# Mixer state sums held in one PSUM tensor, gather order in its first batch, and a rebuilt routing, gather and store pipeline in the last feed-forward stage

A Trainium2 kernel in raw Bass, reviewed for correctness before it was run.

## The reference

~~~python
import numpy as np
import jax
import jax.numpy as jnp
def _softmax(x, axis=-1):
    return jax.nn.softmax(x, axis=axis)
def _gelu(x):
    return jax.nn.gelu(x, approximate=True)
def _silu(x):
    return jax.nn.silu(x)
def _sigmoid(x):
    return jax.nn.sigmoid(x)
def _layernorm(x, axis=-1, eps=1e-05):
    m = jnp.mean(x, axis=axis, keepdims=True)
    v = jnp.var(x, axis=axis, keepdims=True)
    return (x - m) / jnp.sqrt(v + eps)
def _scatter_add(tgt, idx, src, axis=0):
    return tgt.at[idx].add(src)
def _segment_sum(src, seg, n):
    return jax.ops.segment_sum(src, seg, n)
kernel_name = 'mk_macaron_d1_jaxref_r4_932f1e'
def setup_inputs(seed: int=0):
    np.random.seed(seed)
    _w = jnp.asarray
    def _L0_attn_setup():
        import jax, jax.numpy as jnp
        from jax import lax
        import numpy as np
        INPUT_DIM, STATE_DIM, CONV_K, EXPAND = (256, 16, 4, 2)
        INNER = INPUT_DIM * EXPAND
        BATCH, SEQ = (2, 512)
        key = jax.random.key(seed)
        ks = jax.random.split(key, 6)
        x = jax.random.normal(ks[0], (BATCH, SEQ, INPUT_DIM), jnp.float32)
        W_in = jax.random.normal(ks[1], (2 * INNER, INPUT_DIM), jnp.float32) * 0.02
        conv_w = jax.random.normal(ks[2], (INNER, 1, CONV_K), jnp.float32) * 0.1
        conv_b = jnp.zeros((INNER,), jnp.float32)
        A_log = jax.random.normal(ks[3], (INNER, STATE_DIM), jnp.float32)
        D = jnp.ones((INNER,), jnp.float32)
        W_out = jax.random.normal(ks[4], (INPUT_DIM, INNER), jnp.float32) * 0.02
        return {'x': x, 'W_in': W_in, 'conv_w': conv_w, 'conv_b': conv_b, 'A_log': A_log, 'D': D, 'W_out': W_out}
    _L0_attn_in = _L0_attn_setup()
    def _L0_ffn_setup():
        import jax, jax.numpy as jnp
        import numpy as np
        SINKHORN_ITERS = 8
        TEMPERATURE = 1.0
        EPS = 1e-06
        def sinkhorn(t):
            t = jnp.log(jnp.clip(t, EPS)) / TEMPERATURE
            for _ in range(SINKHORN_ITERS):
                t = t - jax.nn.logsumexp(t, axis=-2, keepdims=True)
                t = t - jax.nn.logsumexp(t, axis=-1, keepdims=True)
            return jnp.exp(t)
        key = jax.random.key(seed)
        k1, k2, k3 = jax.random.split(key, 3)
        B, N, D, E = (4, 1024, 256, 8)
        x = jax.random.normal(k1, (B, N, D), dtype=jnp.float32)
        gate_w = jax.random.normal(k2, (D, E), dtype=jnp.float32) * D ** (-0.5)
        experts = jax.random.normal(k3, (E, D, D), dtype=jnp.float32) * D ** (-0.5)
        return {'x': x, 'gate_w': gate_w, 'experts': experts}
    _L0_ffn_in = _L0_ffn_setup()
    _d = {'L0_attn_x': _L0_attn_in['x'], 'L0_attn_W_in': _L0_attn_in['W_in'], 'L0_attn_conv_w': _L0_attn_in['conv_w'], 'L0_attn_conv_b': _L0_attn_in['conv_b'], 'L0_attn_A_log': _L0_attn_in['A_log'], 'L0_attn_D': _L0_attn_in['D'], 'L0_attn_W_out': _L0_attn_in['W_out'], 'L0_ffn_gate_w': _L0_ffn_in['gate_w'], 'L0_ffn_experts': _L0_ffn_in['experts']}
    _x0 = _d['L0_attn_x']
    _d['L0_attn_x'] = jax.random.normal(jax.random.fold_in(jax.random.key(seed), 1), (8, 2048, 256), dtype=_x0.dtype)
    del _x0
    return _d
def reference(L0_attn_x, L0_attn_W_in, L0_attn_conv_w, L0_attn_conv_b, L0_attn_A_log, L0_attn_D, L0_attn_W_out, L0_ffn_gate_w, L0_ffn_experts):
    def _L0_attn_ref(x, W_in, conv_w, conv_b, A_log, D, W_out):
        import jax, jax.numpy as jnp
        from jax import lax
        import numpy as np
        INPUT_DIM, STATE_DIM, CONV_K, EXPAND = (256, 16, 4, 2)
        INNER = INPUT_DIM * EXPAND
        BATCH, SEQ = (2, 512)
        b, s, _ = x.shape
        inner = W_in.shape[0] // 2
        K = conv_w.shape[-1]
        state = A_log.shape[1]
        xr = x @ W_in.T
        x_ssm, res = (xr[..., :inner], xr[..., inner:])
        xc = jnp.transpose(x_ssm, (0, 2, 1))
        xc = jnp.pad(xc, ((0, 0), (0, 0), (K - 1, 0)))
        xc = lax.conv_general_dilated(xc, conv_w, (1,), 'VALID', feature_group_count=inner, dimension_numbers=('NCH', 'OIH', 'NCH'))
        x_conv = jax.nn.silu(jnp.transpose(xc, (0, 2, 1)) + conv_b)
        delta = jax.nn.softplus(x_conv)
        A = -jnp.exp(A_log)
        A_d = jnp.exp(delta[..., None] * A)
        Bx = x_conv * x_conv
        def step(h, inp):
            a_t, bx_t, c_t = inp
            h = a_t * h + bx_t[..., None]
            y = c_t * jnp.sum(h, axis=-1)
            return (h, y)
        h0 = jnp.zeros((b, inner, state), x.dtype)
        _, ys = lax.scan(step, h0, (jnp.moveaxis(A_d, 1, 0), jnp.moveaxis(Bx, 1, 0), jnp.moveaxis(x_conv, 1, 0)))
        y_ssm = jnp.moveaxis(ys, 0, 1)
        y = y_ssm * jax.nn.silu(res) + D * x_conv
        return y @ W_out.T
    def _L0_ffn_ref(x, gate_w, experts):
        import jax, jax.numpy as jnp
        import numpy as np
        SINKHORN_ITERS = 8
        TEMPERATURE = 1.0
        EPS = 1e-06
        def sinkhorn(t):
            t = jnp.log(jnp.clip(t, EPS)) / TEMPERATURE
            for _ in range(SINKHORN_ITERS):
                t = t - jax.nn.logsumexp(t, axis=-2, keepdims=True)
                t = t - jax.nn.logsumexp(t, axis=-1, keepdims=True)
            return jnp.exp(t)
        B, N, D = x.shape
        E = gate_w.shape[-1]
        M = N // E
        gate_logits = jnp.einsum('bnd,de->bne', x, gate_w)
        competitive_gates = sinkhorn(gate_logits)
        vals, idx = jax.lax.top_k(jnp.swapaxes(competitive_gates, -1, -2), M)
        gate_values = jnp.swapaxes(vals, -1, -2)
        routed_indices = jnp.swapaxes(idx, -1, -2)
        b_idx = jnp.arange(B)[:, None, None]
        routed = x[b_idx, routed_indices]
        routed = jnp.transpose(routed, (2, 0, 1, 3))
        outputs = jnp.einsum('ebmd,edf->ebmf', routed, experts)
        outputs = outputs * jnp.transpose(gate_values, (2, 0, 1))[..., None]
        vals_bmed = jnp.transpose(outputs, (1, 2, 0, 3))
        routed_back = jnp.zeros_like(x).at[b_idx, routed_indices].set(vals_bmed)
        return routed_back
    x = L0_attn_x
    x = x + 0.5 * _L0_ffn_ref(_layernorm(x, axis=-1), L0_ffn_gate_w, L0_ffn_experts)
    x = x + _L0_attn_ref(_layernorm(x, axis=-1), L0_attn_W_in, L0_attn_conv_w, L0_attn_conv_b, L0_attn_A_log, L0_attn_D, L0_attn_W_out)
    x = x + 0.5 * _L0_ffn_ref(_layernorm(x, axis=-1), L0_ffn_gate_w, L0_ffn_experts)
    return x
_drawn_inputs = setup_inputs
def setup_inputs(seed=0):
    import zlib
    import numpy as np
    out = dict(_drawn_inputs(seed))
    spreads = {'L0_attn_conv_b': (0.0, 0.1), 'L0_attn_D': (1.0, 0.592)}
    factors = {'L0_attn_A_log': 7.58}
    for name, (base, spread) in spreads.items():
        noise = np.random.default_rng([zlib.crc32(name.encode()), seed]).standard_normal(out[name].shape)
        drawn = base * np.exp(spread * noise) if base else spread * noise
        out[name] = jnp.asarray(drawn.astype(out[name].dtype))
    for name, factor in factors.items():
        out[name] = (out[name] * factor).astype(out[name].dtype)
    return out
~~~

## The kernel before

This version passed the check below.

Parts that the change does not touch are left out, as marked.

~~~python
from contextlib import ExitStack
import numpy as np
import concourse.bass as bass
from concourse import mybir
ALU = mybir.AluOpType
ACT = mybir.ActivationFunctionType
F32 = mybir.dt.float32
BF16 = mybir.dt.bfloat16
I32 = mybir.dt.int32
U32 = mybir.dt.uint32
AX = mybir.AxisListType
P = 128
NB = 8
NT = 2048
D = 256
KD = D // P
T = NT // P
E = 8
M = NT // E
NH = M // P
SL = E * NH
R = NB * E
YR = E * (M + 1)
ITERS = 8
INNER = 512
J = INNER // P
N = 16
KC = 4
CH = 512
C = NT // CH
LN_EPS = 1e-5
CLIP = 1e-6
# ... lines 33 to 36 left out
def constants(nc, g, w, ctx):
    def sb(name, shape, dt=F32):
        return ctx.enter_context(nc.sbuf_tensor(name, shape, dt))
# ... lines 40 to 55 left out
    g.passed_dve, g.passed_pool, g.passed_sp = (
        ctx.enter_context(nc.semaphore(n)) for n in ("passed_dve", "passed_pool", "passed_sp"))
    g.loaded, g.gate_loaded = (ctx.enter_context(nc.semaphore(n)) for n in ("weights_loaded", "gate_loaded"))
    with ExitStack() as c2:
        zrow = c2.enter_context(nc.sbuf_tensor("zero_row", [E, D], F32))
        zeroed = ctx.enter_context(nc.semaphore("zeroed"))
        a_loaded = ctx.enter_context(nc.semaphore("a_log_loaded"))
        a_exp = ctx.enter_context(nc.semaphore("a_exp_done"))
        zero_stored = ctx.enter_context(nc.semaphore("zero_rows_stored"))
# ... lines 65 to 96 left out
def route(nc, g, x, tag):
    x_in = x.rearrange("b (p t) d -> b p t d", t=T)
    xn_out = g.normed.rearrange("(b p t) d -> b p t d", p=P, t=T)
    with ExitStack() as ctx:
        held = nc.snapshot_sems()
        rows = ctx.enter_context(nc.sbuf_tensor(f"gate_rows_{tag}", [P, NT // 2], F32))
# ... lines 103 to 108 left out
def gates_stage(nc, g, x_in, xn_out, rows, tag, ctx):
    def sb(name, shape, dt=F32):
        return ctx.enter_context(nc.sbuf_tensor(f"{name}_{tag}", shape, dt))
    def sem(name):
        return nc.alloc_semaphore(f"{name}_{tag}")
    U = 4
    NB4 = 4
    G2 = T // 2
    LAG = 2
    PARTS = 4
    TP = T // PARTS
# ... lines 120 to 129 left out
    ps_turn = [ctx.enter_context(nc.psum_tensor(f"ps_turn{i}_{tag}", [P, CH], F32)) for i in range(NB4)]
    ps_logit = [ctx.enter_context(nc.psum_tensor(f"ps_logit{i}_{tag}", [P, CH], F32)) for i in range(C)]
# ... lines 132 to 134 left out
    H = 2
    HB = NB // H
# ... lines 137 to 384 left out
def top_stage(nc, g, rows, tag, ctx):
    def sb(name, shape, dt=F32):
        return ctx.enter_context(nc.sbuf_tensor(f"{name}_{tag}", shape, dt))
    def sem(name):
        return nc.alloc_semaphore(f"{name}_{tag}")
# ... lines 390 to 396 left out
    ps_half = ctx.enter_context(nc.psum_tensor(f"ps_half_{tag}", [P, 2 * NH * P], F32))
# ... lines 398 to 403 left out
    ps_t = ctx.enter_context(nc.psum_tensor(f"ps_t_{tag}", [P, CH], F32))
    ps_v = ctx.enter_context(nc.psum_tensor(f"ps_v_{tag}", [P, CH], F32))
# ... lines 406 to 409 left out
    ps_mirror = ctx.enter_context(nc.psum_tensor(f"ps_mirror_{tag}", [P, 2 * M], F32))
    FINAL = (M.bit_length() - 1) % 2
# ... lines 412 to 528 left out
class RankTable:
    NU, GQ = 4, 8
    GROUPS = R * NH // 8
    def __init__(self, ints, floats, at_tile, at_part, key, won, ps, sem, tag):
        self.tile_i, self.part_i = ints
        self.tile_f, self.part_f = floats
# ... lines 535 to 537 left out
def split_tokens(nc, g, dve, k):
    tokens = g.slot_token[:].rearrange("p b s -> p (b s)")
    nc.vector.tensor_scalar(k.part_i, tokens, 4, P - 1, ALU.logical_shift_right, ALU.bitwise_and).then_inc(k.token_step, 1)
    nc.vector.tensor_scalar(k.tile_i, tokens, T - 1, None, ALU.bitwise_and).then_inc(k.token_step, 1)
    dve.wait_ge(k.token_step, 1)
    nc.vector.tensor_copy(k.part_f, k.part_i).then_inc(k.token_step, 1)
# ... lines 544 to 569 left out
def rank_tokens(nc, g, dve, k):
# ... lines 571 to 583 left out
    dve.wait_ge(k.key_step, 4)
    nc.vector.tensor_reduce(k.won, k.key.rearrange("p (b e) t -> p b t e", e=E), AX.X, ALU.max).then_inc(k.key_step, 1)
    dve.wait_ge(k.key_step, 5)
    nc.vector.tensor_copy(g.token_row[:], k.won).then_inc(k.ranked, 1)
def mixer(nc, g, x, ctx):
    def sb(name, shape, dt=F32):
        return ctx.enter_context(nc.sbuf_tensor(name, shape, dt))
    def sem(name):
        return nc.alloc_semaphore(name)
    def ps(name):
        return ctx.enter_context(nc.psum_tensor(name, [P, CH], F32))
    TH = T // 2
    NF, NC = 3, 4
    NS, NX, NY, NOUT = 6, 3, 2, 2
    LEAD = 7
    SKIP = 36
    FFN, FIRST_FFN = 41, 0
    FILL, READ, PICK = FFN, FFN + 7, FFN - 0
    SET = 35
    EARLY = (J * N - READ + 1) // 2 - 1
    BACK = 15
    JOIN = (BACK + TH + 1, BACK + T + 1)
    STATS = (27, 36)
    COPY_OUT, ADD_OUT = (9, 11, 12, 16, 17, 19, 22, 24), (7, 11, 13, 15, 15, 19, 23, 25)
    PUT_OUT = (1, 3, 5, 9, 11, 13, 15, 17)
    BEGIN = (7, 8, 8, 8)
    GATE, COMBINE = (3, 3, 4, 4), (6, 4, 6, 4)
    SILU = {9: ((0,), 1), 25: ((), 2), 35: ((1,), None), 40: ((2,), 3), 58: ((3,), 4)}
    STEP = {9: 1, 27: 2, 43: 3, 59: 4}
    SQUARE = 12
    SCALE = (29, 38)
    TURN = {31: (0, 1), 33: (2, 3), 37: (4, 5), 39: (6, 7)}
    TURNED = {36: (0, 1), 41: (2, 3), 43: (4, 5), 45: (6, 7)}
# ... lines 617 to 626 left out
    END = NB - 1
    END_PUT = {55: (0, 1, 2), 57: (3, 4), 59: (5, 6), 61: (7,)}
    END_COPY = {59: (0, 1), 61: (2,), 62: (3,), 63: (4, 5, 6, 7)}
    END_ADD = {61: 0, 63: 1}
# ... lines 631 to 633 left out
    expert = [sb(f"expert{i}", [P, KD, D]) for i in range(2)]
    slot_now = sb("slot_now", [P, SL], I32)
    gate_now = sb("gate_now", [P, SL])
    row_now = sb("row_now", [P, T], I32)
    stats = sb("m_stats", [P, T, 6])
    moments = sb("m_moments", [P, T, 2])
    rstd = sb("m_rstd", [P, T])
    shift = sb("m_shift", [P, T])
    eps = sb("m_eps", [P, 1])
    ps_sum = [ps(f"ps_states{c}") for c in range(C)]
    ps_proj = [ps(f"ps_proj{i}") for i in range(2)]
    def out_bank(r, last):
        return ps_rows[1 - r % 2 if last else 1]
    ps_rows = [ps(f"ps_rows{i}") for i in range(2)]
    decay_ready = sem("decay_ready")
    state_ready = sem("state_ready")
    pair_added = [sem(f"pair_added{i}") for i in range(NC)]
    pair_used, sum_opened, sum_begun = sem("pair_used"), sem("sum_opened"), sem("sum_begun")
    setup = sem("m_setup")
# ... lines 653 to 693 left out
    PICKED, ROUTED, BROUGHT, NORMED = 0, 2, 4, 0
    ON_ACT = T - 4
    AHEAD = 6
    GROUP = (0, 0, 1, 2, 3, 4, 6)
    none = g.ones[0:1, :].bitcast(BF16)
    GO = G2 // 1
# ... lines 700 to 703 left out
    WHEN = {
# ... lines 705 to 773 left out
    def _(sp):
        def load_expert(nb, e):
            sp.wait_ge(expert_done, count(nb * SL + (e - 2) * NH + NH if e >= 2 else nb * SL))
            sp.dma_start(expert[e % 2][:], g.experts[e].rearrange("(k p) f -> p k f", p=P)
                         ).then_inc(expert_in[e % 2], 16)
        def store_slots(nb, s):
            e, h = s // NH, s % NH
            sp.wait_ge(routed_scaled, nb * SL + s + 1)
            sp.dma_start(routed_v[e, 1 + h * P:1 + (h + 1) * P, :],
                         routed[s % NY][:]).then_inc(routed_out[s % NY], 16)
            if h == NH - 1 and e + 2 < E:
                load_expert(nb, e + 2)
        def store_x1(nb):
            for i in range(2):
                sp.wait_ge(x_in[i], nb * 16)
                sp.dma_start(x2_v[bass.ds(nb, 1), :, i * TH:(i + 1) * TH, :].rearrange("a p t d -> p (a t) d"),
                             x1[:, i * TH:(i + 1) * TH, :]).then_inc(x1_stored[i], 16)
        def body(b, first, more, last):
# ... lines 792 to 804 left out
            if more:
                for i in range(2):
                    sp.wait_ge(x_in[i], (b + 1) * 16)
                    sp.sem_inc(g.passed_sp, 1)
                for s in range(EARLY):
                    store_slots(b + 2, s)
        for e in range(E):
            sp.dma_start(early_expert(e), g.experts[e].rearrange("(k p) f -> p k f", p=P)).then_inc(early_expert_in, 16)
        for i in range(2):
            sp.dma_start(x1[:, i * TH:(i + 1) * TH, :], x_v[0, :, i * TH:(i + 1) * TH, :]).then_inc(early_x_in[i], 16)
        for s in range(SL):
            e, h = s // NH, s % NH
            sp.wait_ge(routed_scaled, s + 1)
            sp.dma_start(routed_v[e, 1 + h * P:1 + (h + 1) * P, :], early(ROUTED, s)).then_inc(routed_out[s % NY], 16)
        for i in range(2):
            sp.wait_ge(x1_joined, (i + 1) * TH)
# ... lines 821 to 826 left out
    def _(pool):
        def pick(nb, s):
            if s == 0:
                pool.wait_ge(now_set, nb * 2)
            pool.wait_ge(pick_turned, nb * SL + (s - NX + 1 if s >= NX else 0))
            pool.sem_inc(g.passed_pool, 1)
            nc.gpsimd.indirect_dma_start(
                out=picked[s % NX][:], out_offset=None, in_=g.normed,
                in_offset=bass.IndirectOffsetOnAxis(ap=slot_now[:, s:s + 1].bitcast(U32), axis=0)
            ).then_inc(picked_in[s % NX], 16)
        def bring_back(nb, t):
            if t == 0:
                pool.wait_ge(rows_set, nb)
                for i in range(NY):
                    pool.wait_ge(routed_out[i], (nb + 1) * 16 * (SL // NY))
                pool.wait_ge(x1_turned, nb * G2)
                pool.sem_inc(g.passed_pool, 1)
            if t == TH:
                pool.wait_ge(y_done, count((nb - 1) * J + 1))
                pool.sem_inc(g.passed_pool, 1)
            nc.gpsimd.indirect_dma_start(
                out=x1[:, t, :], out_offset=None, in_=g.routed[0],
                in_offset=bass.IndirectOffsetOnAxis(ap=row_now[:, t:t + 1].bitcast(U32), axis=0)
            ).then_inc(back_in[t // TH], 16)
        def add_x(nb, i):
            pool.wait_ge(back_in[i], nb * 16 * TH)
            pool.sem_inc(g.passed_pool, 1)
            nc.gpsimd.dma_start(out=x1[:, i * TH:(i + 1) * TH, :],
                                in_=x_v[bass.ds(nb, 1), :, i * TH:(i + 1) * TH, :].rearrange("a p t d -> p (a t) d"),
                                accum_op=ALU.add).then_inc(x_in[i], 16)
        def add_result(b, i):
            if i == 0:
# ... lines 859 to 862 left out
            nc.gpsimd.dma_start(out=x2_v[bass.ds(b, 1), :, 2 * i:2 * i + 2, :].rearrange("a p t d -> p (a t) d"),
                                in_=rows_out[i % NOUT][:], accum_op=ALU.add).then_inc(x2_added[i % NOUT], 16)
        def add_first_units(i):
            pool.wait_ge(x1_stored[0], NB * 16)
# ... lines 867 to 869 left out
            nc.gpsimd.dma_start(out=x2_v[END, :, i * TH:(i + 1) * TH, :], in_=x1[:, i * TH:(i + 1) * TH, :],
                                accum_op=ALU.add).then_inc(end_added[i], 16)
        def add_last_unit(i):
            pool.wait_ge(end_added[i // 2], 16)
            pool.wait_ge(end_copied, G2 + 2 * (i + 1))
            pool.sem_inc(g.passed_pool, 1)
            nc.gpsimd.dma_start(out=x2_v[END, :, 4 * i:4 * i + 4, :],
                                in_=delta[i // 2][:, i % 2 * 4 * D:(i % 2 + 1) * 4 * D].rearrange("p (t d) -> p t d", t=4),
                                accum_op=ALU.add).then_inc(end_out, 16)
        def add_step(b, j):
            pool.wait_ge(soft_done, b * J + j + 1)
            pool.sem_inc(g.passed_pool, 1)
            nc.gpsimd.dma_start(out=delta[j % 2][:], in_=xc_now[j], accum_op=ALU.add).then_inc(step_added[j % 2], 16)
        def body(b, first, more, last):
            if first:
                for s in range(NX + 4 - FIRST_FFN):
                    pick(b + 1, s)
            for q in range(1, J * N, 2):
                if not last or q < J * N - 1:
                    pool.wait_ge(state_ready, b * J * N + q + 1)
                    pool.sem_inc(g.passed_pool, 1)
                    nc.gpsimd.dma_start(out=state[held(q)][:], in_=state[held(q - 1)][:], accum_op=ALU.add
                                        ).then_inc(pair_landed(b, q // 2)[0], 16)
                if last and q in END_ADD:
                    add_first_units(END_ADD[q])
                for r in range(G2):
                    if not first and q == ADD_OUT[r]:
                        add_result(b - 1, r)
                unit = STEP.get(q)
                if unit and not (last and unit == J):
                    add_step(b + unit // J, unit % J)
                if last:
                    continue
# ... lines 903 to 919 left out
        for i in range(NY):
            pool.wait_ge(routed_out[i], 16 * (SL // NY))
        pool.wait_ge(table.ranked, 1)
        pool.sem_inc(g.passed_pool, 1)
        for t in range(T):
# ... lines 925 to 932 left out
    def _(dve):
        def set_slots(nb):
            for i in range(NX):
                dve.wait_ge(picked_in[i], (nb - 1) * 16 * len(range(i, SL, NX)))
            nc.vector.tensor_copy(slot_now[:], g.slot_token[:, bass.ds(nb, 1), :].rearrange("p a s -> p (a s)")).then_inc(now_set, 1)
            dve.wait_ge(routed_scaled, nb * SL)
            nc.vector.tensor_copy(gate_now[:], g.slot_gate[:, bass.ds(nb, 1), :].rearrange("p a s -> p (a s)")).then_inc(now_set, 1)
        def set_rows(nb):
            for i in range(2):
                dve.wait_ge(back_in[i], (nb - 1) * 16 * TH)
            nc.vector.tensor_copy(row_now[:], g.token_row[:, bass.ds(nb, 1), :].rearrange("p a s -> p (a s)")).then_inc(rows_set, 1)
        def measure(nb, t):
            if t % TH == 0:
                dve.wait_ge(x_in[t // TH], nb * 16)
            nc.vector.bn_stats(stats[:, t, :], x1[:, t, :]).then_inc(stats_done, 1)
        def aggregate(nb, i):
# ... lines 949 to 955 left out
            dve.wait_ge(moments_done, nb * T + (i + 1) * TH)
            nc.vector.scalar_tensor_tensor(shift[:, half], moments[:, half, 0], -1.0, rstd[:, half], ALU.mult, ALU.mult
                                           ).then_inc(shift_done, 1)
        def gate(b, j):
            u = b * J + j
            last = isinstance(b, int) and u == NB * J - 1
            if not last:
                dve.wait_ge(pair_used, sums_taken(b, (j + 1) * (N // 2) - 1))
            dve.wait_ge(res_gated, u + 1)
            for c in range(C):
                if last:
                    dve.wait_ge(end_summed, c + 1)
                s = slice(c * CH, (c + 1) * CH)
                nc.vector.tensor_tensor(gate_of[j][:, s], ps_sum[c][:], gate_of[j][:, s], ALU.mult).then_inc(gated, 1)
        def combine(b, j):
            u = b * J + j
            dve.wait_ge(gated, (u + 1) * C)
            if j == 0:
                dve.wait_ge(out_done, b * G2)
            nc.vector.scalar_tensor_tensor(y_now[j], gate_of[j][:], g.skip[:, j:j + 1], xc_now[j], ALU.add, ALU.mult
                                           ).then_inc(y_done, 1)
# ... lines 977 to 981 left out
        def body(b, first, more, last):
            if not last:
                set_rows(b + 1)
            for j in range(J):
                for n in range(N):
# ... lines 987 to 990 left out
                    nc.vector.tensor_tensor_scan(state[held(q)][:], state[held(q)][:], drive[j % 2][:], 0.0,
                                                 ALU.mult, ALU.add).then_inc(state_ready, 1)
                    if not first:
                        finish(b - 1, q)
# ... lines 995 to 1013 left out
        rank_tokens(nc, g, dve, table)
        dve.wait_ge(table.ranked, 1)
        nc.vector.memset(conv_in[:, 0:KC - 1], 0.0).then_inc(setup, 1)
        nc.vector.memset(eps[:], LN_EPS).then_inc(setup, 1)
# ... lines 1018 to 1021 left out
        def join(p):
# ... lines 1023 to 1027 left out
            at = 2 * p % TH * D
            nc.vector.tensor_tensor(rows, rows, state[BROUGHT + i][:, at:at + 2 * D], ALU.add).then_inc(x1_joined, 2)
        def measure_pair(p):
            dve.wait_ge(x1_joined, 2 * p + 2)
# ... lines 1032 to 1056 left out
        dve.wait_ge(soft_done, 1)
        nc.vector.tensor_tensor(delta[0][:], delta[0][:], xc_now[0], ALU.add).then_inc(early_step, 1)
        batches(dve, body)
        for q in range(COMBINE[J - 1] + 1):
            finish(NB - 1, q)
    @block.scalar
    def _(act):
        def read_bank(nb, s):
# ... lines 1065 to 1069 left out
            if s == 1:
                act.wait_ge(now_set, nb * 2)
            if s:
                act.wait_ge(routed_out[(s - 1) % NY], (nb * (SL // NY) + (s - 1) // NY) * 16)
                nc.scalar.activation(routed[(s - 1) % NY][:], ps_rows[0][:, CH - D:CH], ACT.Identity,
                                     scale=gate_now[:, s - 1:s]).then_inc(routed_scaled, 1)
        def deviation(nb, i):
            half = slice(i * TH, (i + 1) * TH)
            act.wait_ge(moments_done, nb * T + (i + 1) * TH)
            act.wait_ge(normed, count((nb - 2) * T + (i + 1) * TH))
            nc.scalar.activation(rstd[:, half], moments[:, half, 1], ACT.Ln, bias=eps[:, 0:1]).then_inc(log_done, 1)
            act.wait_ge(log_done, 2 * nb + i + 1)
            nc.scalar.activation(rstd[:, half], rstd[:, half], ACT.Exp, scale=-0.5).then_inc(rstd_done, 1)
        def normalise(nb, t):
# ... lines 1084 to 1086 left out
            nc.scalar.activation(x1[:, t, :], x1[:, t, :], ACT.Identity, bias=shift[:, t:t + 1], scale=rstd[:, t:t + 1]
                                 ).then_inc(normed, 1)
        def copy_turned(nb, i):
            act.wait_ge(x1_turned, nb * G2 + i + 1)
            nc.scalar.copy(x1t[:].rearrange("p k (n t) -> p t k n", t=T)[:, 2 * i:2 * i + 2],
                           ps_rows[i % 2][:].rearrange("p (t k n) -> p t k n", t=2, k=KD)).then_inc(x1t_copied, 1)
        def copy_ssm(b, j, c):
            u = b * J + j
            act.wait_ge(ssm_done, u * C + c + 1)
            if c == 0:
                act.wait_ge(conv_done, u * C)
            nc.scalar.copy(conv_in[:, KC - 1 + c * CH:KC - 1 + (c + 1) * CH], ps_proj[c % 2][:]).then_inc(ssm_copied, 1)
        def copy_conv(b, j, c):
            u = b * J + j
            act.wait_ge(conv_done, u * C + c + 1)
            if c == 0:
                act.wait_ge(decay_ready, count((u - 1) * N))
            nc.scalar.copy(delta[j % 2][:, c * CH:(c + 1) * CH], ps_proj[c % 2][:]).then_inc(conv_copied, 1)
        def copy_out(b, r, last):
            act.wait_ge(out_done, b * G2 + r + 1)
# ... lines 1107 to 1116 left out
        def begin_sum(b, j):
            act.wait_ge(*pair_landed(b, j * (N // 2)))
            for c in range(C):
                act.wait_ge(sum_opened, (b * J + j - 1) * C + c + 1)
                nc.scalar.copy(ps_sum[c][:], state[held(j * N + 1)][:, c * CH:(c + 1) * CH]).then_inc(sum_begun, 1)
        def copy_res(b, j, c):
            u = b * J + j
            act.wait_ge(res_done, u * C + c + 1)
            if c == 0:
                act.wait_ge(*((y_done, count(u - 1)) if j % 2 == 0 else (out_done, b * G2)))
            nc.scalar.copy(gate_of[j][:, c * CH:(c + 1) * CH], ps_proj[c % 2][:]).then_inc(res_copied, 1)
        def gate_res(b, j):
            u = b * J + j
            act.wait_ge(res_copied, (u + 1) * C)
            nc.scalar.activation(gate_of[j][:], gate_of[j][:], ACT.Silu).then_inc(res_gated, 1)
        def activate(b, j):
            u = b * J + j
# ... lines 1134 to 1151 left out
        def square(b, j):
            u = b * J + j
            act.wait_ge(xc_done, u)
            act.wait_ge(state_ready, count((u - 1) * N))
            nc.scalar.activation(drive[j % 2][:], xc_now[j], ACT.Square).then_inc(drive_done, 1)
        def decay(b, q, first):
# ... lines 1158 to 1274 left out
    def _(pe):
        def fill_bank(nb, s):
# ... lines 1277 to 1281 left out
            if s:
                e = (s - 1) // NH
                pe.wait_ge(expert_in[e % 2], ((nb - 1) * (E // 2) + e // 2 + 1) * 16)
                for k in range(KD):
                    mm = nc.tensor.matmul(ps_rows[0][:, CH - D:CH], picked_t[(s - 1) % 2][:, k, :], expert[e % 2][:, k, :],
                                          start=(k == 0), stop=(k == KD - 1))
                mm.then_inc(expert_done, 1)
            if s < SL:
                full = [len([v for v in range(SL) if v % NX == i]) for i in range(NX)]
                pe.wait_ge(picked_in[s % NX], ((nb - 1) * full[s % NX] + s // NX + 1) * 16)
                for k in range(KD):
                    mm = nc.tensor.transpose(ps_rows[0][:, k * P:(k + 1) * P], picked[s % NX][:, k * P:(k + 1) * P], g.ident[:])
                mm.then_inc(pick_turned, 1)
        def turn_x1(nb, i):
            pe.wait_ge(normed, (nb - 1) * T + 2 * i + 2)
            if i >= 2:
                pe.wait_ge(x1t_copied, count((nb - 1) * G2 + i - 1))
            elif i == 0:
                pe.wait_ge(routed_scaled, (nb + 1) * SL)
            else:
                pe.wait_ge(out_copied, count((nb - 1) * G2))
            for t in (2 * i, 2 * i + 1):
                for k in range(KD):
# ... lines 1305 to 1329 left out
        def add_state(q):
            pe.wait_ge(state_ready, END * J * N + q + 1)
            for c in range(C):
                mm = nc.tensor.matmul(ps_sum[c][:], g.ident[:], state[held(q)][:, c * CH:(c + 1) * CH],
                                      start=False, stop=(q == J * N - 1))
                if q == J * N - 1:
                    mm.then_inc(end_summed, 1)
        def project_end(k):
            if k == 0:
# ... lines 1339 to 1341 left out
            if k == G2:
                pe.wait_ge(y_done, END * J + 4)
            pe.wait_ge(end_copied, count(k - 1))
            r, units = k % G2, (range(J - 1) if k < G2 else (J - 1,))
            for t in (2 * r, 2 * r + 1):
# ... lines 1347 to 1351 left out
        def project_out(b, r, last):
            if r:
                pe.wait_ge(out_copied, b * G2 + (r - 1 if last else r))
            else:
                pe.wait_ge(y_done, (b + 1) * J)
                pe.wait_ge(x1t_copied, (NB - 1) * G2 if last else (b + 1) * G2)
            for t in (2 * r, 2 * r + 1):
                for j in range(J):
# ... lines 1360 to 1369 left out
        def body(b, first, more, last):
            for j in range(J):
                for n in range(1, N, 2):
                    q = j * N + n
                    opening = first and j == 0
                    if n == 1 and not opening:
                        for c in range(C):
                            pe.wait_ge(gated, (b * J + j - 1) * C + c + 1)
                            nc.tensor.matmul(ps_sum[c][:].rearrange("p (a n) -> p a n", a=2), none[:, 0:P],
                                             none.unsqueeze(1).to_broadcast([1, 2, 2 * P]), start=True, stop=False
# ... lines 1380 to 1413 left out
        for s in range(SL + 1):
            if s < SL:
                pe.wait_ge(early_pick_in[s // 2], 2 * 16)
                pe.wait_ge(pick_copied, count(s - 1))
                for k in range(KD):
                    mm = nc.tensor.transpose(ps_sum[s % 2][:, k * P:(k + 1) * P], early(PICKED, s)[:, k * P:(k + 1) * P], g.ident[:])
                mm.then_inc(pick_turned, 1)
            if s:
                e = (s - 1) // NH
                pe.wait_ge(pick_copied, s)
                pe.wait_ge(routed_scaled, count(s - 2))
                if s == 1:
                    pe.wait_ge(early_expert_in, E * 16)
# ... lines 1427 to 1455 left out
        for r in range(G2):
            project_end(G2 + r)
def ffn(nc, g, x, out, ctx):
    def sb(name, shape, dt=F32):
        return ctx.enter_context(nc.sbuf_tensor(name, shape, dt))
    def sem(name):
        return ctx.enter_context(nc.semaphore(name))
    def ps(name):
        return ctx.enter_context(nc.psum_tensor(name, [P, CH], F32))
    NX = NY = NK = 8
    NT4 = 4
    BRING, JOIN, LOAD = SL + 6, SL + 10, 3
    RANKED = 11
    expert = sb("f_expert", [P, E, KD, D])
    slot_now = [sb(f"f_slot_now{i}", [P, SL], I32) for i in range(2)]
    row_now = [sb(f"f_row_now{i}", [P, T], I32) for i in range(2)]
    picked = [sb(f"f_picked{i}", [P, D]) for i in range(NX)]
    picked_t = [sb(f"f_picked_t{i}", [P, KD, P]) for i in range(NT4)]
    routed = [sb(f"f_routed{i}", [P, D]) for i in range(NY)]
    back = [sb(f"f_back{i}", [P, D]) for i in range(NK)]
    total = [sb(f"f_total{i}", [P, T, D]) for i in range(2)]
    ps_turn = [ps(f"f_ps_turn{i}") for i in range(NT4)]
    ps_out = [ps(f"f_ps_out{i}") for i in range(NT4)]
    expert_in, now_set, rows_set = sem("f_expert_in"), sem("f_now_set"), sem("f_rows_set")
    picked_in = [sem(f"f_picked_in{i}") for i in range(NX)]
    routed_out = [sem(f"f_routed_out{i}") for i in range(NY)]
    back_in = [sem(f"f_back_in{i}") for i in range(NK)]
    x_in = [sem(f"f_x_in{i}") for i in range(2)]
    out_stored = [sem(f"f_out_stored{i}") for i in range(2)]
    turned, copied, product, scaled, added = (
        sem(n) for n in ("f_turned", "f_copied", "f_product", "f_scaled", "f_added"))
    table = RankTable(ints=[sb(f"f_token_i{i}", [P, R * NH], I32)[:] for i in range(2)],
                      floats=[sb(f"f_token_f{i}", [P, R * NH])[:] for i in range(2)],
                      at_tile=sb("f_at_tile", [P, R * NH, T], BF16)[:],
                      at_part=[sb(f"f_at_part{i}", [P, 8, P], BF16)[:] for i in range(4)],
                      key=sb("f_key", [P, R, T])[:], won=sb("f_won", [P, NB, T])[:], ps=ps_turn[2:4], sem=sem, tag="last")
    x_v = x.rearrange("b (p t) d -> b p t d", t=T)
    out_v = out.rearrange("b (p t) d -> b p t d", t=T)
    routed_v = [table.rearrange("(m e) d -> e m d", e=E) for table in g.routed]
    block = ctx.enter_context(nc.Block())
    def rounds(turn):
        for b in range(NB + 2):
            turn(b)
    def there(b):
        return 0 <= b < NB
    def behind(b, s, lag):
        k = (lag - s + SL - 1) // SL
        return b - k, s - lag + SL * k
    @block.sync
    def _(sp):
        def load_x(b):
            sp.dma_start(total[b % 2][:], x_v[b]).then_inc(x_in[b % 2], 16)
        def turn(b):
            for s in range(SL):
                e, h = s // NH, s % NH
                if there(b):
                    sp.wait_ge(scaled, b * SL + s + 1)
                    sp.dma_start(routed_v[b][e, 1 + h * P:1 + (h + 1) * P, :],
                                 routed[s % NY][:]).then_inc(routed_out[s % NY], 16)
                if s == LOAD and there(b - 1) and there(b - 3):
                    sp.wait_ge(out_stored[(b - 1) % 2], (b - 1) // 2 * 16)
                    load_x(b - 1)
                if s == JOIN - SL + 2 and there(b - 2):
                    sp.wait_ge(added, (b - 1) * T)
                    sp.dma_start(out_v[b - 2], total[b % 2][:]).then_inc(out_stored[b % 2], 16)
        for e in range(E):
            sp.dma_start(expert[:, e, :, :], g.experts[e].rearrange("(k p) f -> p k f", p=P)).then_inc(expert_in, 16)
        load_x(0)
        load_x(1)
        rounds(turn)
        for odd in range(2):
            sp.wait_ge(out_stored[odd], NB // 2 * 16)
    @block.gpsimd
    def _(pool):
        def turn(b):
            for s in range(SL):
                if there(b):
                    if s == 0:
                        pool.wait_ge(now_set, b + 1)
                    pool.wait_ge(turned, count(b * SL + s - NX + 1))
                    pool.sem_inc(g.passed_pool, 1)
                    nc.gpsimd.indirect_dma_start(
                        out=picked[s % NX][:], out_offset=None, in_=g.normed,
                        in_offset=bass.IndirectOffsetOnAxis(ap=slot_now[b % 2][:, s:s + 1].bitcast(U32), axis=0)
                    ).then_inc(picked_in[s % NX], 16)
                m, t = behind(b, s, BRING)
                if there(m):
                    if t == 0:
                        pool.wait_ge(rows_set, m + 1)
                        for k in range(NY):
                            pool.wait_ge(routed_out[k], (m + 1) * 16 * (SL // NY))
                    pool.wait_ge(added, count(m * T + t - NK + 1))
                    pool.sem_inc(g.passed_pool, 1)
                    nc.gpsimd.indirect_dma_start(
                        out=back[t % NK][:], out_offset=None, in_=g.routed[m],
                        in_offset=bass.IndirectOffsetOnAxis(ap=row_now[m % 2][:, t:t + 1].bitcast(U32), axis=0)
                    ).then_inc(back_in[t % NK], 16)
        rounds(turn)
    @block.vector
    def _(dve):
        def set_slots(b):
            for k in range(NX):
                dve.wait_ge(picked_in[k], count((b - 1) * 16 * (SL // NX)))
            nc.vector.tensor_copy(slot_now[b % 2][:], g.slot_token[:, b, :]
                                  ).then_inc(now_set, 1)
        def set_rows(b):
            for k in range(NK):
                dve.wait_ge(back_in[k], count((b - 1) * 16 * (T // NK)))
            nc.vector.tensor_copy(row_now[b % 2][:], g.token_row[:, b, :]
                                  ).then_inc(rows_set, 1)
        def turn(b):
            for s in range(SL):
                if there(b):
                    dve.wait_ge(turned, b * SL + s + 1)
                    dve.wait_ge(product, count(b * SL + s - NT4 + 1))
                    nc.vector.tensor_copy(picked_t[s % NT4][:].rearrange("p k n -> p (k n)"),
                                          ps_turn[s % (NT4 if b else 2)][:, 0:KD * P]).then_inc(copied, 1)
                if b == 0 and 1 <= s < 1 + table.GROUPS // 2:
                    for i in range(2 * (s - 1), 2 * s):
                        spread_parts(nc, g, dve, table, i)
                if b == 0 and s == RANKED:
                    rank_tokens(nc, g, dve, table)
                    dve.wait_ge(table.ranked, 1)
                if s == 2 and there(b + 1):
                    set_slots(b + 1)
                m, t = behind(b, s, JOIN)
                if there(m):
                    if t == 0:
                        dve.wait_ge(x_in[m % 2], (m // 2 + 1) * 16)
                    dve.wait_ge(back_in[t % NK], (m * (T // NK) + t // NK + 1) * 16)
                    nc.vector.tensor_tensor(total[m % 2][:, t, :], total[m % 2][:, t, :], back[t % NK][:], ALU.add
                                            ).then_inc(added, 1)
                if s == RANKED + 1 and there(b):
                    set_rows(b)
        set_slots(0)
        split_tokens(nc, g, dve, table)
        rounds(turn)
    @block.scalar
    def _(act):
        def slots(b):
            for s in range(SL):
                act.wait_ge(product, b * SL + s + 1)
                act.wait_ge(routed_out[s % NY], (b * (SL // NY) + s // NY) * 16)
                nc.scalar.activation(routed[s % NY][:], ps_out[s % NT4][:, 0:D], ACT.Identity,
                                     scale=g.slot_gate[:, bass.ds(b, 1), s:s + 1].rearrange("p a s -> p (a s)")).then_inc(scaled, 1)
        slots(0)
        with act.Fori(1, NB) as b:
            slots(b)
    @block.tensor
    def _(pe):
        def turn(b, s):
            pe.wait_ge(picked_in[s % NX], (b * (SL // NX) + s // NX + 1) * 16)
            banks = 2 if isinstance(b, int) else NT4
            pe.wait_ge(copied, count(b * SL + s - banks + 1))
            for k in range(KD):
                mm = nc.tensor.transpose(ps_turn[s % banks][:, k * P:(k + 1) * P], picked[s % NX][:, k * P:(k + 1) * P], g.ident[:])
            mm.then_inc(turned, 1)
        def apply_expert(b, s):
            pe.wait_ge(copied, b * SL + s + 1)
            pe.wait_ge(scaled, count(b * SL + s - NT4 + 1))
            for k in range(KD):
                mm = nc.tensor.matmul(ps_out[s % NT4][:, 0:D], picked_t[s % NT4][:, k, :], expert[:, s // NH, k, :],
                                      start=(k == 0), stop=(k == KD - 1))
            mm.then_inc(product, 1)
        def slots(b):
            for s in range(SL + 1):
                if s < SL:
                    turn(b, s)
                if s == 1 and isinstance(b, int):
                    pe.wait_ge(expert_in, E * 16)
                if s:
                    apply_expert(b, s - 1)
                if isinstance(b, int) and 2 <= s < 2 + table.GROUPS // 2:
                    for i in range(2 * (s - 2), 2 * (s - 1)):
                        rank_group(nc, pe, table, i)
        slots(0)
        pe.wait_ge(copied, SL)
        pe.wait_ge(table.ranked, 1)
        with pe.Fori(1, NB) as b:
            slots(b)
# ... lines 1636 to 1648 left out
def kernel(L0_attn_x, L0_attn_W_in, L0_attn_conv_w, L0_attn_conv_b, L0_attn_A_log, L0_attn_D, L0_attn_W_out,
# ... lines 1650 to 1654 left out
    def given(name, a):
        a = np.ascontiguousarray(a)
        arrays[name] = a
        return nc.dram_tensor(name, a.shape, mybir.dt.from_np(a.dtype), kind="ExternalInput").ap()
# ... lines 1659 to 1668 left out
    w.out = nc.dram_tensor("out", (NB, NT, D), F32, kind="ExternalOutput").ap()
    g.normed = nc.dram_tensor("normed_rows", (NB * NT, D), F32).ap()
    g.routed = [nc.dram_tensor(f"routed_rows{i}", (YR, D), F32).ap() for i in range(NB)]
    g.x2 = nc.dram_tensor("x2_rows", (NB, NT, D), F32).ap()
# ... lines 1673 to 1676 left out
~~~

## The change

In the mixer, the four state-sum banks become one PSUM tensor, so that a unit's gate is one Vector multiply over 2048 columns. In the first batch, part of the gathers is issued after the first state-pair add. The last feed-forward stage gives every slot of a batch its own picked and routed buffer, and indexes its gathers straight from the stored slot and row tables. It gathers rows into whole-batch buffers at four rows per five slots, adds them in groups of four tiles, and spreads out the expert loads.

~~~diff
--- before.py
+++ after.py
@@ -639,9 +639,10 @@
     moments = sb("m_moments", [P, T, 2])
     rstd = sb("m_rstd", [P, T])
     shift = sb("m_shift", [P, T])
     eps = sb("m_eps", [P, 1])
-    ps_sum = [ps(f"ps_states{c}") for c in range(C)]
+    ps_states = ctx.enter_context(nc.psum_tensor("ps_states", [P, NT], F32))
+    ps_sum = [ps_states[:, c * CH:(c + 1) * CH] for c in range(C)]
     ps_proj = [ps(f"ps_proj{i}") for i in range(2)]
     def out_bank(r, last):
         return ps_rows[1 - r % 2 if last else 1]
     ps_rows = [ps(f"ps_rows{i}") for i in range(2)]
@@ -881,16 +882,19 @@
             pool.sem_inc(g.passed_pool, 1)
             nc.gpsimd.dma_start(out=delta[j % 2][:], in_=xc_now[j], accum_op=ALU.add).then_inc(step_added[j % 2], 16)
         def body(b, first, more, last):
             if first:
-                for s in range(NX + 4 - FIRST_FFN):
+                for s in range(NX + 1):
                     pick(b + 1, s)
             for q in range(1, J * N, 2):
                 if not last or q < J * N - 1:
                     pool.wait_ge(state_ready, b * J * N + q + 1)
                     pool.sem_inc(g.passed_pool, 1)
                     nc.gpsimd.dma_start(out=state[held(q)][:], in_=state[held(q - 1)][:], accum_op=ALU.add
                                         ).then_inc(pair_landed(b, q // 2)[0], 16)
+                if first and q == 1:
+                    for s in range(NX + 1, NX + 4):
+                        pick(b + 1, s)
                 if last and q in END_ADD:
                     add_first_units(END_ADD[q])
                 for r in range(G2):
                     if not first and q == ADD_OUT[r]:
@@ -961,11 +965,12 @@
             last = isinstance(b, int) and u == NB * J - 1
             if not last:
                 dve.wait_ge(pair_used, sums_taken(b, (j + 1) * (N // 2) - 1))
             dve.wait_ge(res_gated, u + 1)
-            for c in range(C):
-                if last:
-                    dve.wait_ge(end_summed, c + 1)
+            if not last:
+                nc.vector.tensor_tensor(gate_of[j][:], ps_states[:], gate_of[j][:], ALU.mult).then_inc(gated, C)
+            for c in range(C if last else 0):
+                dve.wait_ge(end_summed, c + 1)
                 s = slice(c * CH, (c + 1) * CH)
                 nc.vector.tensor_tensor(gate_of[j][:, s], ps_sum[c][:], gate_of[j][:, s], ALU.mult).then_inc(gated, 1)
         def combine(b, j):
             u = b * J + j
@@ -1461,26 +1466,30 @@
     def sem(name):
         return ctx.enter_context(nc.semaphore(name))
     def ps(name):
         return ctx.enter_context(nc.psum_tensor(name, [P, CH], F32))
-    NX = NY = NK = 8
+    NX = NY = SL
     NT4 = 4
-    BRING, JOIN, LOAD = SL + 6, SL + 10, 3
+    GROUP = 4
+    NG = T // GROUP
+    BRING, STEP = SL + 6, 5
+    def rows_due(n):
+        return T * NB if n >= NB * SL else max(0, (n - BRING) * (STEP - 1) // STEP)
+    def slot_of(m):
+        return next(n for n in range(NB * SL + 1) if rows_due(n) >= (m + 1) * T)
     RANKED = 11
     expert = sb("f_expert", [P, E, KD, D])
-    slot_now = [sb(f"f_slot_now{i}", [P, SL], I32) for i in range(2)]
-    row_now = [sb(f"f_row_now{i}", [P, T], I32) for i in range(2)]
     picked = [sb(f"f_picked{i}", [P, D]) for i in range(NX)]
     picked_t = [sb(f"f_picked_t{i}", [P, KD, P]) for i in range(NT4)]
     routed = [sb(f"f_routed{i}", [P, D]) for i in range(NY)]
-    back = [sb(f"f_back{i}", [P, D]) for i in range(NK)]
+    rows = [sb(f"f_rows{i}", [P, T, D]) for i in range(2)]
     total = [sb(f"f_total{i}", [P, T, D]) for i in range(2)]
     ps_turn = [ps(f"f_ps_turn{i}") for i in range(NT4)]
     ps_out = [ps(f"f_ps_out{i}") for i in range(NT4)]
-    expert_in, now_set, rows_set = sem("f_expert_in"), sem("f_now_set"), sem("f_rows_set")
+    expert_in = [sem(f"f_expert_in{e}") for e in range(E)]
     picked_in = [sem(f"f_picked_in{i}") for i in range(NX)]
     routed_out = [sem(f"f_routed_out{i}") for i in range(NY)]
-    back_in = [sem(f"f_back_in{i}") for i in range(NK)]
+    back_in = [[sem(f"f_back_in{i}_{q}") for q in range(NG)] for i in range(2)]
     x_in = [sem(f"f_x_in{i}") for i in range(2)]
     out_stored = [sem(f"f_out_stored{i}") for i in range(2)]
     turned, copied, product, scaled, added = (
         sem(n) for n in ("f_turned", "f_copied", "f_product", "f_scaled", "f_added"))
@@ -1492,105 +1501,101 @@
     x_v = x.rearrange("b (p t) d -> b p t d", t=T)
     out_v = out.rearrange("b (p t) d -> b p t d", t=T)
     routed_v = [table.rearrange("(m e) d -> e m d", e=E) for table in g.routed]
     block = ctx.enter_context(nc.Block())
-    def rounds(turn):
-        for b in range(NB + 2):
-            turn(b)
-    def there(b):
-        return 0 <= b < NB
-    def behind(b, s, lag):
-        k = (lag - s + SL - 1) // SL
-        return b - k, s - lag + SL * k
     @block.sync
     def _(sp):
-        def load_x(b):
-            sp.dma_start(total[b % 2][:], x_v[b]).then_inc(x_in[b % 2], 16)
-        def turn(b):
-            for s in range(SL):
-                e, h = s // NH, s % NH
-                if there(b):
-                    sp.wait_ge(scaled, b * SL + s + 1)
-                    sp.dma_start(routed_v[b][e, 1 + h * P:1 + (h + 1) * P, :],
-                                 routed[s % NY][:]).then_inc(routed_out[s % NY], 16)
-                if s == LOAD and there(b - 1) and there(b - 3):
-                    sp.wait_ge(out_stored[(b - 1) % 2], (b - 1) // 2 * 16)
-                    load_x(b - 1)
-                if s == JOIN - SL + 2 and there(b - 2):
-                    sp.wait_ge(added, (b - 1) * T)
-                    sp.dma_start(out_v[b - 2], total[b % 2][:]).then_inc(out_stored[b % 2], 16)
+        def load_x(m):
+            if m >= 2:
+                sp.wait_ge(added, (m - 1) * NG)
+            sp.dma_start(total[m % 2][:], x_v[m]).then_inc(x_in[m % 2], 16)
+        def store_out(m):
+            sp.wait_ge(added, (m + 1) * NG)
+            sp.dma_start(out_v[m], rows[m % 2][:]).then_inc(out_stored[m % 2], 16)
+        inside = [m for m in range(NB) if slot_of(m) + 5 < NB * SL]
         for e in range(E):
-            sp.dma_start(expert[:, e, :, :], g.experts[e].rearrange("(k p) f -> p k f", p=P)).then_inc(expert_in, 16)
+            if e >= 2:
+                sp.wait_ge(turned, (e - 2) * NH + 1)
+            sp.dma_start(expert[:, e, :, :], g.experts[e].rearrange("(k p) f -> p k f", p=P)).then_inc(expert_in[e], 16)
         load_x(0)
-        load_x(1)
-        rounds(turn)
-        for odd in range(2):
-            sp.wait_ge(out_stored[odd], NB // 2 * 16)
+        for n in range(NB * SL):
+            b, s = n // SL, n % SL
+            sp.wait_ge(scaled, n + 1)
+            sp.dma_start(routed_v[b][s // NH, 1 + s % NH * P:1 + (s % NH + 1) * P, :],
+                         routed[s % NY][:]).then_inc(routed_out[s % NY], 16)
+            if n == SL:
+                load_x(1)
+            for m in inside:
+                if n == slot_of(m) + 5:
+                    store_out(m)
+                    load_x(m + 2)
+        for m in range(len(inside), NB - 1):
+            store_out(m)
+            if m + 2 < NB:
+                load_x(m + 2)
+        for q in range(NG):
+            sp.wait_ge(added, (NB - 1) * NG + q + 1)
+            sp.dma_start(out_v[NB - 1, :, q * GROUP:(q + 1) * GROUP, :],
+                         rows[(NB - 1) % 2][:, q * GROUP:(q + 1) * GROUP, :]).then_inc(out_stored[(NB - 1) % 2], 16)
+        sp.wait_ge(out_stored[0], NB // 2 * 16)
+        sp.wait_ge(out_stored[1], (NB // 2 - 1 + NG) * 16)
     @block.gpsimd
     def _(pool):
-        def turn(b):
-            for s in range(SL):
-                if there(b):
-                    if s == 0:
-                        pool.wait_ge(now_set, b + 1)
-                    pool.wait_ge(turned, count(b * SL + s - NX + 1))
-                    pool.sem_inc(g.passed_pool, 1)
-                    nc.gpsimd.indirect_dma_start(
-                        out=picked[s % NX][:], out_offset=None, in_=g.normed,
-                        in_offset=bass.IndirectOffsetOnAxis(ap=slot_now[b % 2][:, s:s + 1].bitcast(U32), axis=0)
-                    ).then_inc(picked_in[s % NX], 16)
-                m, t = behind(b, s, BRING)
-                if there(m):
-                    if t == 0:
-                        pool.wait_ge(rows_set, m + 1)
-                        for k in range(NY):
-                            pool.wait_ge(routed_out[k], (m + 1) * 16 * (SL // NY))
-                    pool.wait_ge(added, count(m * T + t - NK + 1))
-                    pool.sem_inc(g.passed_pool, 1)
-                    nc.gpsimd.indirect_dma_start(
-                        out=back[t % NK][:], out_offset=None, in_=g.routed[m],
-                        in_offset=bass.IndirectOffsetOnAxis(ap=row_now[m % 2][:, t:t + 1].bitcast(U32), axis=0)
-                    ).then_inc(back_in[t % NK], 16)
-        rounds(turn)
+        def pick(b, s):
+            pool.wait_ge(turned, count(b * SL + s - NX + 1))
+            pool.sem_inc(g.passed_pool, 1)
+            nc.gpsimd.indirect_dma_start(
+                out=picked[s % NX][:], out_offset=None, in_=g.normed,
+                in_offset=bass.IndirectOffsetOnAxis(ap=g.slot_token[:, b, s:s + 1].bitcast(U32), axis=0)
+            ).then_inc(picked_in[s % NX], 16)
+        def bring(m, t):
+            if m == 0 and t == 0:
+                pool.wait_ge(table.ranked, 1)
+            if t == 0:
+                pool.wait_ge(out_stored[m % 2], m // 2 * 16)
+                for k in range(NY):
+                    pool.wait_ge(routed_out[k], (m + 1) * 16 * (SL // NY))
+            pool.sem_inc(g.passed_pool, 1)
+            nc.gpsimd.indirect_dma_start(
+                out=rows[m % 2][:, t, :], out_offset=None, in_=g.routed[m],
+                in_offset=bass.IndirectOffsetOnAxis(ap=g.token_row[:, m, t:t + 1].bitcast(U32), axis=0)
+            ).then_inc(back_in[m % 2][t // GROUP], 16)
+        for n in range(NB * SL):
+            pick(n // SL, n % SL)
+            for v in range(rows_due(n), rows_due(n + 1)):
+                bring(v // T, v % T)
     @block.vector
     def _(dve):
-        def set_slots(b):
-            for k in range(NX):
-                dve.wait_ge(picked_in[k], count((b - 1) * 16 * (SL // NX)))
-            nc.vector.tensor_copy(slot_now[b % 2][:], g.slot_token[:, b, :]
-                                  ).then_inc(now_set, 1)
-        def set_rows(b):
-            for k in range(NK):
-                dve.wait_ge(back_in[k], count((b - 1) * 16 * (T // NK)))
-            nc.vector.tensor_copy(row_now[b % 2][:], g.token_row[:, b, :]
-                                  ).then_inc(rows_set, 1)
-        def turn(b):
+        def add_group(v):
+            m, q = v // NG, v % NG
+            part = slice(q * GROUP, (q + 1) * GROUP)
+            if q == 0:
+                dve.wait_ge(x_in[m % 2], (m // 2 + 1) * 16)
+            dve.wait_ge(back_in[m % 2][q], (m // 2 + 1) * 16 * GROUP)
+            nc.vector.tensor_tensor(rows[m % 2][:, part, :], rows[m % 2][:, part, :], total[m % 2][:, part, :], ALU.add
+                                    ).then_inc(added, 1)
+        def groups_due(n):
+            return rows_due(n - 2) // GROUP
+        def slots(b):
             for s in range(SL):
-                if there(b):
-                    dve.wait_ge(turned, b * SL + s + 1)
-                    dve.wait_ge(product, count(b * SL + s - NT4 + 1))
-                    nc.vector.tensor_copy(picked_t[s % NT4][:].rearrange("p k n -> p (k n)"),
-                                          ps_turn[s % (NT4 if b else 2)][:, 0:KD * P]).then_inc(copied, 1)
+                n = b * SL + s
+                for v in range(groups_due(n), groups_due(n + 1)):
+                    add_group(v)
+                dve.wait_ge(turned, b * SL + s + 1)
+                dve.wait_ge(product, count(b * SL + s - NT4 + 1))
+                nc.vector.tensor_copy(picked_t[s % NT4][:].rearrange("p k n -> p (k n)"),
+                                      ps_turn[s % (NT4 if b else 2)][:, 0:KD * P]).then_inc(copied, 1)
                 if b == 0 and 1 <= s < 1 + table.GROUPS // 2:
                     for i in range(2 * (s - 1), 2 * s):
                         spread_parts(nc, g, dve, table, i)
                 if b == 0 and s == RANKED:
                     rank_tokens(nc, g, dve, table)
                     dve.wait_ge(table.ranked, 1)
-                if s == 2 and there(b + 1):
-                    set_slots(b + 1)
-                m, t = behind(b, s, JOIN)
-                if there(m):
-                    if t == 0:
-                        dve.wait_ge(x_in[m % 2], (m // 2 + 1) * 16)
-                    dve.wait_ge(back_in[t % NK], (m * (T // NK) + t // NK + 1) * 16)
-                    nc.vector.tensor_tensor(total[m % 2][:, t, :], total[m % 2][:, t, :], back[t % NK][:], ALU.add
-                                            ).then_inc(added, 1)
-                if s == RANKED + 1 and there(b):
-                    set_rows(b)
-        set_slots(0)
         split_tokens(nc, g, dve, table)
-        rounds(turn)
+        for b in range(NB):
+            slots(b)
+        for v in range(groups_due(NB * SL), NB * NG):
+            add_group(v)
     @block.scalar
     def _(act):
         def slots(b):
             for s in range(SL):
@@ -1620,10 +1625,10 @@
         def slots(b):
             for s in range(SL + 1):
                 if s < SL:
                     turn(b, s)
-                if s == 1 and isinstance(b, int):
-                    pe.wait_ge(expert_in, E * 16)
+                if s and (s - 1) % NH == 0 and isinstance(b, int):
+                    pe.wait_ge(expert_in[(s - 1) // NH], 16)
                 if s:
                     apply_expert(b, s - 1)
                 if isinstance(b, int) and 2 <= s < 2 + table.GROUPS // 2:
                     for i in range(2 * (s - 2), 2 * (s - 1)):
~~~

## The check

The check is the build for the chip, then a run in the instruction-level simulator with its race detector on. The run must end, and the outputs must be finite and agree with the reference within bounds. The ways it can end:

A. it passes
B. a data race: two accesses to the same memory (SBUF, PSUM or DRAM) that nothing orders, a PSUM bank conflict among them
C. a semaphore race: a wait that different increments can meet, or an increment or clear that is not ordered with a wait and can change what the wait sees
D. deadlock or hang: instructions wait on each other for ever, whether the build finds the cycle, the simulator stops, or the run times out
E. NaN or inf turns up in an output or on the way
F. wrong values: finite, but they differ from the reference by more than the check allows
G. a read of memory that was never written or still holds another tile's data, or an access out of bounds
H. the build refuses the kernel: no space, an operand or instruction that the hardware rules do not allow, or a check of the builder such as low-precision accumulation
I. the chip stops the program with an error

## The review, before the run

**Gate over four banks.** `ps_states` is [128, 2048] fp32, which is four banks, so with `ps_proj` and `ps_rows` the mixer still uses eight. Each `ps_sum[c]` slice covers exactly one bank, so each matmul stays in one bank.

The non-last path already waited once, on `pair_used`, for all four chunks. The merged read therefore needs no further wait. PE reopens bank c after `gated` reaches `(b * J + j - 1) * C + c + 1`. One `.then_inc(gated, C)` satisfies all four waits, later than before. `x1_joined` already takes steps of 2 from VectorE. The PSUM page caps one matmul output at a bank, and the advanced-details page lets one instruction read several banks. Only one operand is in PSUM. The last unit keeps its per-bank `end_summed` waits.

**First-batch picks (least trusted).** Picks 0..3 now come first, then the pair add for q=1, then picks 4..6. Pick 3 needs one turn of batch 1, as before. Picks 4..6 newly wait behind `state_ready >= 2`. A cycle would need the scans of q=0,1 to depend on pick 4 or later. That means ScalarE reading slot 4 of batch 1, or waiting for PE work behind that slot's fill, before `decay(0, 1)`. The schedule is not fully visible, but the old prologue covered NX plus four slots, and pick 3 already feeds a fourth fill. Pick order and counts are unchanged.

**Slot buffers in `ffn`.** NX = NY = SL = 16, so each buffer is used once per batch.
- A pick waits `turned >= (b-1)*16 + s + 1`, and PE waits `picked_in[s] >= (b+1)*16`.
- ScalarE waits `routed_out[s] >= b*16`, so in batch 0 this wait never waits on SP, which is still loading experts.
- Expert e waits `turned >= 2e-3`, and PE needs it at step 2e+1. PE waits on each `expert_in[e]` before first use.

**Row gathers.** `rows_due(n)` is (n-22)*4//5, so batch m's first row is brought at pool step 23+20m for m ≤ 5.
- That row needs stores up to slot 16m+15, whose picks are already issued.
- It also needs `store_out(m-2)`, which SP reaches at slot 7+20m.
- At n=127 the pool issues rows 84..127, after `pick(127)`. Batch 6 waits on `store_out(4)`, also at n=127. Batch 7 waits on `store_out(5)`, whose rows are already issued.

**Adds.** At slot n VectorE only needs rows issued by pool step n-2. `groups_due(128)` is 83//4 = 20, so the tail adds groups 20..31, and all 32 are done. VectorE passes batch m's last group at slot 43+20m, and SP waits for it at 47+20m. No cycle closes.

**Semaphore totals.** `back_in[m%2][q]` gains 4×16 per batch and the wait is `(m//2+1)*16*GROUP`. Batch m+2 cannot start until `store_out(m)` has landed, so increments cannot mix. `inside` is batches 0..4. Loads 0..7 are each issued once, and `x_in` reaches 64 on each parity. `out_stored[0]` ends at 64 and `out_stored[1]` at (3+4)*16 = 112, matching the final waits.

**Reuse in flight.** `total[m%2]` is reloaded after `added >= (m-1)*NG`. `rows[m%2]` is rewritten after its store. The DRAM gather of `g.routed[m]` waits on all sixteen stores of that batch.

**Indices and dtypes.** `g.slot_token` takes shifts and masks, so it holds integers. `g.token_row` receives a converting copy of the float `k.won`, so it should be int32. The pool waits `table.ranked` before the first bring, and nothing rewrites either table afterwards.

**Space and numerics.** The stage's tiles come to about 135 KiB per partition, against about 208 KiB usable before the constants. PSUM stays at eight banks. The stage takes about 21 more semaphores, which should fit. The sum is the same two fp32 operands.

A 86%, B 3%, C 1%, D 5%, E 0.5%, F 1.5%, G 0.5%, H 2%, I 0.5%.

Forecast: A

## The result

The version passed the check. It also gave the right result on a Trainium2 chip.

## Why

**One gate over four banks.** In the non-last branch, `dve.wait_ge(pair_used, sums_taken(b, (j + 1) * (N // 2) - 1))` stands ahead of the multiply. The version before also waited there once and then read all four banks, so the merged read needs no new order. PE reopens bank c only after `pe.wait_ge(gated, (b * J + j - 1) * C + c + 1)`. One `.then_inc(gated, C)` meets all four waits once the whole read is done. An increment of 1 would have left `combine`, which waits `(u + 1) * C`, short for ever (not run). The last unit keeps its four `end_summed` waits, because PE finishes those banks one by one.

**Picks behind the first pair add.** The pool now issues picks 0 to 3, waits `state_ready` at 2, issues the pair add, then picks 4 to 6. A cycle would need the first two scans to depend on pick 4 or later. The ScalarE and PE schedules that settle this are partly left out. The passing run shows that no such dependence blocks.

**Row gathers.** `rows_due(n)` is (n-22)*4//5, so batch m's first row is issued at pool step 23+20m for m up to 5. By then all sixteen picks of batch m are issued, so its `routed_out` waits can be met. `rows[m % 2]` is rewritten only after `pool.wait_ge(out_stored[m % 2], m // 2 * 16)`.

**The end of the loop.** At step 127 the pool issues `pick(127)` and then rows 84 to 127. Batch 7's rows need the store of slot 127, which needs VectorE's copy of slot 127. In VectorE's program `add_group` comes before that copy. `rows_due(n - 2)` in `groups_due` keeps this safe: `groups_due(128)` is 83//4 = 20, so groups 20 to 31 wait for the tail.

Had `groups_due` used `rows_due(n)`, its value at 128 would be 32. VectorE would wait at group 24 for `load_x(6)` ahead of its own copy of slot 127. SP issues that load only after its wait on `scaled` for slot 127, ScalarE would wait for `product`, and PE for `copied`: a deadlock (not run).

In the tail, `store_out(5)` needs groups 20 to 23, whose rows the pool issues before batch 6. `load_x(6)` and `load_x(7)` follow `store_out(4)` and `store_out(5)`. VectorE asks for those loads only at groups 24 and 28.

**Shared semaphores.** Four gathers share one `back_in` cell, and the wait is for all 64 of a batch's increments. Batch m+2 uses the same cell only after batch m's result is stored. A cell shared by adjacent batches would have let increments of batch m+1 help to meet batch m's wait (not run).

The closing count also had to change. The last batch is stored in four pieces, so `out_stored[1]` ends at (3+4)*16 = 112. The old `NB // 2 * 16` is only 64 and would have let SP finish early (not run).

**Index tables.** The gathers read `g.slot_token` and `g.token_row` directly. `token_row` is written inside this stage by `rank_tokens`, and `pool.wait_ge(table.ranked, 1)` comes before the first bring. The sixteen `routed_out` waits of batch 0 give the same order by a longer way, because VectorE waits `table.ranked` before its copies of slots 12 to 15.

**Expert loads.** Each expert has its own semaphore. PE needs expert e at step 2e+1, while SP's load waits only `turned` at 2e-3, so the load never depends on the matmul it feeds.

**Not settled.** No run with a part left out is shown, so the role of each wait is argued from code. How the mixer's and this stage's blocks are ordered at their borders is in lines left out.

## On a chip

A simulator pass is no proof for the chip, where a PSUM bank collision, the Trainium skill's PSUM page says, ends the run with status 1004 and mostly wrong reads. For this version the reported Trainium2 run gave the right result, so the single four-bank Vector read and the new gather schedule worked there. That rests on the reported result, which does not say how many runs were made.

## The review in hindsight

The forecast was right. The step that decided it was counting the lag at the loop's end: "`groups_due(128)` is 83//4 = 20, so the tail adds groups 20..31". That is where the adds, the copy of slot 127 and the 44 remaining gathers could have closed a cycle.

The gate was closed soundly as well, by noting that the old code already read four banks behind one wait.

One statement is too wide: "VectorE passes batch m's last group at slot 43+20m, and SP waits for it at 47+20m" holds only for m up to 4. Batches 5 to 7 are added after the slot loop. "No cycle closes" therefore also needed `load_x(6)` and `load_x(7)` set against groups 24 and 28, which the review did not do. It changes nothing in the result.

The pick order was named as least trusted and kept a chance for D. With the schedule partly left out, that was fair.

## What to carry to other kernels

When a pipeline's rates are rewritten as a formula, evaluate it at the last trip, where the remaining work is released at once, and check that no engine waits for that work before its own step that feeds it. When several DMAs share a semaphore, check that the wait is for their full total and that the next user cannot start before that total has landed. When reads of several banks are merged into one instruction, check that the wait ahead of it covers every bank and that the increment equals the sum of the old ones. When a final store is split into pieces, recount the closing wait.
